# A change to a kernel

A Trainium2 kernel in raw Bass. Each change is traced through the code before it is run; then its result is given, and at the end why.

## The inputs

From the reference program:

~~~python
kernel_name = 'mk_gnn_resnorm_d1_gnn_r8_15c3ff'
~~~

The reference program's inputs, by name, type and shape:

~~~text
x: float32 [1250, 768]
src: int32 [41250]
dst: int32 [41250]
edge_weight1: float32 [41250, 1]
L0_gnn_W_ah: float32 [768, 768]
L0_gnn_b_ah: float32 [768]
L0_gnn_W0: float32 [768, 768]
L0_gnn_a_src0: float32 [4, 192]
L0_gnn_a_dst0: float32 [4, 192]
L0_gnn_b0: float32 [768]
L0_gnn_W1: float32 [768, 768]
L0_gnn_a_src1: float32 [4, 192]
L0_gnn_a_dst1: float32 [4, 192]
L0_gnn_b1: float32 [768]
L0_gnn_W2: float32 [768, 768]
L0_gnn_a_src2: float32 [4, 192]
L0_gnn_a_dst2: float32 [4, 192]
L0_gnn_b2: float32 [768]
L0_gnn_W_out: float32 [2304, 768]
L0_gnn_b_out: float32 [768]
~~~

## The kernel

This version passes the check below. Parts that the changes do not touch are left out, as marked.

~~~python
from contextlib import ExitStack
import concourse.bass as bass
from concourse import mybir
N, D = 1250, 768
LAYERS, HEADS = 3, 4
C = D // HEADS
EDGES = 41250
SLOPE = 0.2
EPS = 1e-05
PT = 125
NT = N // PT
KP = 128
KT = D // KP
LH = LAYERS * HEADS
CK = 3
CHUNKS = EDGES // (PT * CK)
FIELD = 7
DSLOTS = 4
SPARE = 8
AHEAD = CHUNKS + SPARE
BANK = 512
COLS = [(c, min(BANK, N - c)) for c in range(0, N, BANK)]
GROUPS = [(g, min(4, NT - g)) for g in range(0, NT, 4)]
HALF = D // 2
HW = C + 1
PAIRS = LH // 2
HI_FIRST = 3
HEAD_START = 3
FEAT = 6
EARLY = 2
U_AT = 3
PK = 2 * C // KP
OK = LAYERS * KT
PSLOTS = 4
XSLOTS = 2
VSLOTS = 5
NOBODY = -3.0e38
HUGE = 1.0e30
def gnn_program(nc, x, src, dst, W_ah, b_ah, W_all, a_all, b_all, W_out, b_out, out):
    f32, f32r, f16, bf16, i32 = mybir.dt.float32, mybir.dt.float32r, mybir.dt.float16, mybir.dt.bfloat16, mybir.dt.int32
    ALU, ACT, AX = mybir.AluOpType, mybir.ActivationFunctionType, mybir.AxisListType
    ds = bass.ds
    h_dram = nc.dram_tensor("h_dram", (LH, N, C), f32).ap()
    as_dram = nc.dram_tensor("as_dram", (LH, N), f32).ap()
    u_dram = nc.dram_tensor("u_dram", (2 * LH, N), f32).ap()
    xs_dram = nc.dram_tensor("xs_dram", (NT, KP, OK, PT), f32).ap()
    with ExitStack() as ctx:
        def sb(name, shape, dt=f32):
            return ctx.enter_context(nc.sbuf_tensor(name, shape, dt))
        def sem(name):
            return ctx.enter_context(nc.semaphore(name))
        at = {}
        def region(name, words):
            at[name] = -(-nc.sbuf_base // 32) * 32
            return sb(name, [128, words])
        R_CNT = region("R_CNT", NT * N + 4)
        R_CNTT = region("R_CNTT", NT * N + 4)
        R_SMALL = region("R_SMALL", 4072)
        R_HOUT = region("R_HOUT", 2 * D)
        R_X1 = region("R_X1", 7592)
        R_W = region("R_W", OK * D)
        assert at["R_SMALL"] == at["R_CNTT"] + 4 * (NT * N + 4)
        def rounded(name, region, start, shape):
            return nc.alloc_sbuf_tensor_at(name, [128, *shape], f32r, offset=at[region] + 4 * start)
        def view(region, start, rows, shape, dt=f32):
            size = 1
            for s in shape:
                size *= s
            words = size * (2 if dt in (f16, bf16) else 4) // 4
            v = region[0:rows, start:start + words]
            if dt != f32:
                v = v.bitcast(dt)
            names = "abcd"[:len(shape)]
            if len(shape) > 1:
                v = v.rearrange(f"p ({' '.join(names)}) -> p {' '.join(names)}",
                                **dict(zip(names[1:], shape[1:])))
            return v, start + words
        cnt, _ = view(R_CNT, 0, PT, (NT, N))
        cntT, _ = view(R_CNTT, 0, PT, (NT, N))
# ... lines 80 to 86 left out
        x1T, _ = view(R_X1, 0, KP, (KT, N))
        xin, _ = view(R_CNTT, 0, PT, (NT, D))
        Wv, o = view(R_SMALL, 0, KP, (VSLOTS, D))
        Wa, _ = view(R_SMALL, o, KP, (2, C), bf16)
        W_ah_sb, o = view(R_W, 0, KP, (KT, D))
        xT, _ = view(R_W, o, KP, (KT, N))
        W_sb, _ = view(R_W, 0, KP, (LAYERS, KT, D))
        Wo_sb, _ = view(R_W, 0, KP, (OK, D))
        src1h, o = view(R_SMALL, 0, PT, (CK, N), f16)
        dst1h, o = view(R_SMALL, o, PT, (2, CK, 128), f16)
        diag, o = view(R_SMALL, o, PT, (2 * N - PT + 1,), f16)
        nodes, _ = view(R_SMALL, o, PT, (N,), f16)
        dist, _ = view(R_X1, o_dist, PT, (DSLOTS, CK, PT))
        asB, o = view(R_SMALL, 0, PT, (2, N))
        masked, _ = view(R_SMALL, o, PT, (2, N), bf16)
        z, _ = view(R_SMALL, 2 * N, PT, (2, NT, LH))
        uB, o = view(R_CNT, 0, PT, (2, 2, N))
        expo, o = view(R_CNT, o, PT, (XSLOTS, N))
        prob, _ = view(R_CNT, o, PT, (PSLOTS, N))
        hB, _ = view(R_SMALL, 0, PT, (2, NT, HW))
        att, o = view(R_X1, 0, PT, (NT, 2 * C))
        xsT, _ = view(R_X1, o, KP, (PK, N))
        Wo_hi = rounded("Wo_hi", "R_CNTT", 0, (OK, D))
        Wo_lo = rounded("Wo_lo", "R_W", 0, (OK, D))
        xs_first, _ = view(R_CNT, 0, KP, (OK, PT))
        xs_raw = [view(R_CNT, 9508, KP, (OK, PT))[0], view(R_CNT, 2 * N, KP, (OK, PT))[0]]
        xs_hi = [rounded("xs_hi0", "R_X1", 0, (OK, PT)), rounded("xs_hi1", "R_CNT", 5000, (OK, PT))]
        xs_lo = [rounded("xs_lo0", "R_X1", 2256, (OK, PT)), rounded("xs_lo1", "R_CNT", 5000 + 2256, (OK, PT))]
        early = OK - PK
        xres, _ = view(R_HOUT, 0, PT, (2, D))
        yt, o = view(R_SMALL, OK * D - NT * N - 4, PT, (2, D))
        boB, _ = view(R_SMALL, o, PT, (D,))
        yo, _ = view(R_X1, 2 * 2256, PT, (2, D))
        h_outs, _ = view(R_HOUT, 0, 128, (2, D))
        h_out = h_outs[0:PT]
        aB = h_outs
        ident = sb("ident", [128, 128])
        ident16 = diag[:, N - PT:N]
        zero16 = diag[:, 0:PT]
        before = sb("before", [NT, NT])
        u_place = sb("u_place", [128, NT * 2 * LH])
        u = u_place[0:PT].rearrange("p (t h) -> p t h", t=NT)
        V = u_place[:, 0:KT * 2 * LH].rearrange("p (k h) -> p k h", k=KT)
        asad = sb("asad", [PT, NT, 2 * LH])
        s08 = sb("s08", [PT, NT, LH])
        s02 = sb("s02", [PT, NT, LH])
        amax = sb("amax", [PT, NT, LH])
        asadT = h_outs[0:2 * LH].rearrange("p a f -> p (a f)")[:, 0:N]
# ... lines 135 to 143 left out
        mv = sb("mv", [PT, 2, 2])
        rstd = sb("rstd", [PT, 2, 2])
        epsc = sb("epsc", [PT, 1])
        uT, _ = view(R_SMALL, 0, 2 * LH, (N,))
        ps = ctx.enter_context(nc.psum_tensor("ps", [128, 8 * BANK], f32))
        bank = lambda b: ps[:, b * BANK:(b + 1) * BANK]
        def out_at(q, t):
            return t * 256 + (3 * BANK if q == 1 and t >= 4 else 0)
        OWN_FIRST = list(range(4, NT)) + list(range(4))
        names = """edges_in x_in wah_in small_in consts_made edges_f edgesT_ps edgesT_sb reach_sb reachT_ps
            ab_sb rows_ps table_sb xT_ps xT_even xT_odd dst_ready dist_done onehot_ready onehot_free acc_ready acc_free
            v_made x1_ps x1_sb asad_ps asadT_ps asadT_sb as_stored
            cntT_ps cntT_sb masked_done max_made mask_ready scores_ready b_pair_sb uT_ps uT_sb u_stored
            w_in h_ps h_sb x_ready exp_done p_ready p_used hB_ones
            rsum_sb rinv_sb out_evac attT_ps attT_sb xs_stored xs_free u_used wo_in
            first_in late_hi late_lo bo_in wo_hi wo_used wo_lo xs_hi xs_lo res_used y_ps y_sum stat_done std_done yo_ready chain pchain amax_done""".split()
        S = {n: sem(n) for n in names}
        asB_in = [sem("asB_in0"), sem("asB_in1")]
        h_stored = [sem("h_stored0"), sem("h_stored1")]
        uB_in = [sem("uB_in0"), sem("uB_in1")]
# ... lines 164 to 170 left out
        def chunks_of(eng, b):
            v = eng.value_load(table[0:1, ds(b, 1)], min_val=SPARE << 2 * FIELD,
                               max_val=(AHEAD + CHUNKS * NT + 1 << 2 * FIELD) - 1)
            n = 1 << FIELD
            return eng.snap(v % n), eng.snap(v // n % n), eng.snap(v // (n * n))
        @block.sync
        def _(sp):
            sp.dma_start(e_int[:, 0], dst.rearrange("(c k e) -> c k e", k=CK, e=PT)).then_inc(S["edges_in"], 16)
            sp.dma_start(e_int[:, 1], src.rearrange("(c k e) -> c k e", k=CK, e=PT)).then_inc(S["edges_in"], 16)
            sp.dma_start(xin, x.rearrange("(t p) f -> p t f", p=PT)).then_inc(S["x_in"], 16)
            sp.dma_start(W_ah_sb, W_ah.rearrange("(k p) f -> p k f", p=KP)).then_inc(S["wah_in"], 16)
            sp.dma_start(b_ah_sb[:], b_ah).then_inc(S["small_in"], 16)
            sp.dma_start(b_all_sb[:], b_all).then_inc(S["small_in"], 16)
            sp.wait_ge(S["acc_ready"], NT)
            for l in range(LAYERS):
                if l > 0:
                    sp.wait_ge(S["v_made"], 2 * HEADS * KT * l)
                sp.dma_start(aB.rearrange("p w f -> p (w f)"),
                             a_all[l:l + 1].rearrange("l w f -> l (w f)").broadcast_to((KP, 2 * D))).then_inc(a_in[l], 16)
                for k in range(KT):
                    i = KT * l + k
                    if i >= VSLOTS:
                        sp.wait_ge(S["v_made"], 2 * HEADS * (i - VSLOTS + 1))
                    sp.dma_start(Wv[:, i % VSLOTS], W_all[l, k * KP:(k + 1) * KP]).then_inc(wv_in[i % VSLOTS], 16)
            sp.wait_ge(S["x1_ps"], KT)
            for l in range(LAYERS):
                sp.dma_start(W_sb[:, l], W_all[l].rearrange("(k p) f -> p k f", p=KP)).then_inc(S["w_in"], 16)
                if l == 0:
                    sp.wait_ge(S["asadT_sb"], 1)
                    sp.dma_start(as_dram, asadT[0:LH]).then_inc(S["as_stored"], 16)
                    sp.wait_ge(S["as_stored"], 16)
                    for hh in range(2):
                        sp.dma_start(asB[:, hh], as_dram[hh:hh + 1].broadcast_to((PT, N))).then_inc(asB_in[hh], 16)
                if l + 1 < LAYERS:
                    sp.wait_ge(S["w_in"], 16 * (l + 1))
            for hh in range(2, LH):
                sp.wait_ge(S["max_made"], NT * (hh - 1))
                sp.dma_start(asB[:, hh % 2], as_dram[hh:hh + 1].broadcast_to((PT, N))).then_inc(asB_in[hh % 2], 16)
            sp.wait_ge(S["uT_sb"], len(GROUPS))
            sp.dma_start(u_dram, uT).then_inc(S["u_stored"], 16)
            sp.wait_ge(S["u_stored"], 16)
            uu = u_dram.rearrange("(w h) n -> h w n", w=2)
            def load_u(p, q):
                sp.dma_start(uB[:, q], uu[ds(2 * p + q, 1)].broadcast_to((PT, 2, N))).then_inc(uB_in[q], 16)
            def load_h(p, q):
                sp.dma_start(hB[:, q, :, 0:C], h_dram[ds(2 * p + q, 1)].rearrange("o (t n) c -> n (o t) c", n=PT)
                             ).then_inc(hB_in[q], 16)
            for q in range(2):
                load_u(0, q)
            sp.wait_ge(h_stored[0], 16 * (NT // 2 + 1))
            sp.wait_ge(h_stored[1], 16 * (NT // 2 + 1))
            sp.wait_ge(S["hB_ones"], 1)
            for q in range(2):
                load_h(0, q)
            sp.wait_ge(h_stored[0], 16 * (LAYERS * NT // 2 + 1))
            sp.wait_ge(h_stored[1], 16 * (LAYERS * NT // 2 + 1))
            with sp.Fori(1, PAIRS) as p:
                for q in range(2):
                    sp.wait_ge(S["u_used"], 2 * p + q - 1)
                    load_u(p, q)
                    sp.wait_ge(S["p_used"], PSLOTS + NT * (2 * p + q - 1))
                    load_h(p, q)
            sp.wait_ge(S["xs_stored"], 16 * PK * (PAIRS - 1))
            sp.wait_ge(S["u_used"], LH - 1)
            sp.dma_start(xs_first[:, 0:early], xs_dram[0, :, 0:early]).then_inc(S["first_in"], 16)
            sp.wait_ge(S["u_used"], LH)
            sp.dma_start(xs_raw[1][:, 0:early], xs_dram[1, :, 0:early]).then_inc(xs_in[1], 16)
            def load_xs(t):
                if t >= 3:
                    sp.wait_ge(S["xs_hi"], t - 2)
                    sp.wait_ge(S["xs_lo"], t - 2)
                sp.dma_start(xs_raw[t % 2], xs_dram[t]).then_inc(xs_in[t % 2], 16)
            def load_res(t):
                if t >= 2:
                    sp.wait_ge(S["res_used"], t - 1)
                sp.dma_start(xres[:, t % 2], x[t * PT:(t + 1) * PT]).then_inc(res_in[t % 2], 16)
            def store(t):
                sp.wait_ge(S["yo_ready"], t + 1)
                sp.dma_start(out[t * PT:(t + 1) * PT], yo[:, t % 2]).then_inc(out_stored[t % 2], 16)
# ... lines 250 to 265 left out
        def _(pool):
            n = [0]
            def link(ins):
                n[0] += 1
                ins.then_inc(S["pchain"], 1)
                pool.wait_ge(S["pchain"], n[0])
# ... lines 272 to 287 left out
            nc.gpsimd.iota(chunkno[:, 1:2], pattern=[[0, 1]], base=1, channel_multiplier=1,
                           allow_small_or_imprecise_dtypes=True).then_inc(S["consts_made"], 1)
            pool.wait_ge(S["u_stored"], 16)
            nc.gpsimd.memset(hB[:, :, :, C:HW], 1.0).then_inc(S["hB_ones"], 1)
            pool.wait_ge(S["p_used"], PSLOTS + NT)
            pool.dma_start(Wo_sb, W_out.rearrange("(k p) f -> p k f", p=KP)).then_inc(S["wo_in"], 16)
            pool.sem_inc(S["xs_free"], 1)
            with pool.Fori(0, PAIRS) as p:
                for k in range(PK):
                    pool.wait_ge(S["attT_sb"], 9 * p + 3 * k + 4)
                    pool.dma_start(xs_dram.rearrange("t p k n -> p k t n")[:, ds(PK * p + k, 1)],
                                   xsT[:, k].rearrange("p (o t n) -> p o t n", o=1, n=PT)).then_inc(S["xs_stored"], 16)
                pool.wait_ge(S["xs_stored"], 16 * PK * (p + 1))
                pool.sem_inc(S["xs_free"], 1)
        @block.scalar
        def _(act):
# ... lines 304 to 306 left out
            def distances(b, c, g):
                act.wait_ge(S["dst_ready"], g + 1)
                act.wait_ge(S["edgesT_sb"], 2)
                for k in range(CK):
                    nc.scalar.activation(dist[:, ds(g % DSLOTS, 1), k], nodes[:, ds(b * PT, PT)].rearrange("p (o n) -> p o n", o=1),
                                         ACT.Abs, bias=edgeT[:, 0, k, ds(c, 1)], scale=-1.0).then_inc(S["dist_done"], 1)
# ... lines 313 to 325 left out
            def counts_out(b2, half):
                act.wait_ge(S["acc_ready"], 2 * b2 + half + 1)
                nc.scalar.copy(cnt[:, ds(2 * b2 + half, 1)],
                               ps[0:PT, half * 3 * BANK:half * 3 * BANK + N].rearrange("p (o n) -> p o n", o=1)
                               ).then_inc(S["acc_free"], 1)
# ... lines 331 to 339 left out
            for i in range(0, KT * len(GROUPS), 2):
                k, (g, w) = i // len(GROUPS), GROUPS[i % len(GROUPS)]
                act.wait_ge(S["xT_ps"], i + 1)
                nc.scalar.copy(xT[:, k, g * PT:(g + w) * PT], bank(4 + i % 4)[:, 0:w * PT]).then_inc(S["xT_even"], 1)
            act.wait_ge(S["small_in"], 32)
            for step in range(KT * KT):
# ... lines 346 to 350 left out
                if step % KT == KT - 1:
                    m = step // KT
                    act.wait_ge(S["x1_ps"], m + 1)
                    o = (m % 2) * 3 * BANK
                    nc.scalar.activation(x1T[:, m], ps[:, o:o + N], ACT.Relu, bias=b_ah_sb[:, m:m + 1]
                                         ).then_inc(S["x1_sb"], 1)
            act.wait_ge(S["v_made"], 2 * HEADS * KT * LAYERS)
            act.wait_ge(S["asadT_ps"], 1)
            nc.scalar.copy(asadT, ps[0:2 * LH, 0:N]).then_inc(S["asadT_sb"], 1)
            act.wait_ge(S["as_stored"], 16)
            act.wait_ge(S["asad_ps"], 1)
            act.sem_inc(h_stored[0], 16)
            act.sem_inc(h_stored[1], 16)
            def h_tile(l, t):
                act.wait_ge(S["h_ps"], NT * l + t + 1)
                act.wait_ge(h_stored[t % 2], 16 * (NT // 2 * l + t // 2 + 1))
                nc.scalar.copy(h_out[:, t % 2].rearrange("p (c f) -> p c f", c=2),
                               ps[0:PT, (t % 2) * 2 * BANK:(t % 2 + 1) * 2 * BANK]
                               .rearrange("p (c f) -> p c f", c=2)[:, :, 0:HALF]).then_inc(S["h_sb"], 1)
                act.wait_ge(S["h_sb"], NT * l + t + 3)
                act.dma_start(h_dram.rearrange("(l h) n c -> n l h c", l=LAYERS)[t * PT:(t + 1) * PT, ds(l, 1)],
                              h_out[:, t % 2].rearrange("p (o h c) -> p o h c", o=1, h=HEADS)
                              ).then_inc(h_stored[t % 2], 16)
            def exp_tile(p, r):
                p, r = p + r // (2 * NT), r % (2 * NT)
                n = 2 * NT * p + r
                act.wait_ge(S["x_ready"], n + 1)
                act.wait_ge(S["p_used"], n + 1)
                act.wait_ge(S["scores_ready"], 1)
                nc.scalar.activation(prob[:, r % PSLOTS], expo[:, r % XSLOTS], ACT.Exp,
                                     bias=s02[:, r % NT, ds(2 * p + r // NT, 1)]).then_inc(S["exp_done"], 1)
            act.sem_inc(S["exp_done"], XSLOTS)
            act.sem_inc(S["out_evac"], NT + 1)
            act.sem_inc(S["attT_sb"], 1)
            with act.Fori(0, LAYERS - 1) as l:
                for t in range(NT):
                    h_tile(l, t)
            for t in range(NT):
                h_tile(LAYERS - 1, t)
                if t >= NT - PSLOTS // 2:
                    exp_tile(0, 2 * (t - (NT - PSLOTS // 2)))
                    exp_tile(0, 2 * (t - (NT - PSLOTS // 2)) + 1)
                if t == U_AT:
                    for i, (g, w) in enumerate(GROUPS):
                        act.wait_ge(S["uT_ps"], i + 1)
                        nc.scalar.copy(uT[:, g * PT:(g + w) * PT], bank(5 + i)[0:2 * LH, 0:w * PT]
                                       ).then_inc(S["uT_sb"], 1)
            def head_out(p, q):
                act.wait_ge(S["rinv_sb"], 2 * p + q + 1)
                if q == 0:
                    act.wait_ge(S["attT_ps"], 9 * p + 1)
                for t in range(NT):
                    o = out_at(q, t)
                    nc.scalar.activation(att[:, t, q * C:(q + 1) * C], ps[0:PT, o:o + C], ACT.Copy,
                                         scale=rinv[:, q, t:t + 1]).then_inc(S["out_evac"], 1)
            def features(p, k):
                if k == 0:
                    act.wait_ge(S["xs_free"], p + 1)
                    nc.scalar.copy(b_pair[:], b_all_sb[:, ds(PK * p, PK)]).then_inc(S["b_pair_sb"], 1)
                    act.wait_ge(S["b_pair_sb"], p + 1)
                for i, (g, w) in enumerate(GROUPS):
                    act.wait_ge(S["attT_ps"], 9 * p + 3 * k + i + 2)
                    nc.scalar.activation(xsT[:, k, g * PT:(g + w) * PT], bank(5 + i)[:, 0:w * PT], ACT.Relu,
                                         bias=b_pair[:, k:k + 1]).then_inc(S["attT_sb"], 1)
            def pair(p, last):
                for r in range(NT, 2 * NT if last else 3 * NT):
                    exp_tile(p, r)
                    if r == NT + EARLY:
                        head_out(p, 0)
                    if r == 2 * NT + EARLY:
                        head_out(p, 1)
                    if not last and r >= 3 * NT - PK:
                        features(p, r - (3 * NT - PK))
                if last:
                    act.wait_ge(S["p_ready"], LH * NT)
                    act.wait_ge(S["wo_in"], 16)
                    for k in range(HI_FIRST):
                        round_wo(k)
                    head_out(p, 1)
                    for k in range(PK):
                        features(p, k)
            def round_wo(k):
                nc.scalar.copy(Wo_hi[:, k], Wo_sb[:, k]).then_inc(S["wo_hi"], 1)
            for r in range(PSLOTS, NT):
                exp_tile(0, r)
            with act.Fori(0, PAIRS - 1) as p:
                pair(p, False)
            pair(PAIRS - 1, True)
            act.wait_ge(xs_in[1], 16)
            act.wait_ge(S["p_used"], PSLOTS + LH * NT)
            nc.scalar.copy(xs_hi[1][:, 0:early], xs_raw[1][:, 0:early]).then_inc(S["xs_hi"], 1)
            act.wait_ge(S["attT_sb"], 9 * PAIRS + 1)
            nc.scalar.copy(xs_hi[1][:, early:OK], xsT[:, :, PT:2 * PT]).then_inc(S["late_hi"], 1)
            for k in range(HI_FIRST, OK):
                round_wo(k)
            for t in range(NT):
                if 2 <= t + 1 < NT:
# ... lines 448 to 450 left out
                    act.wait_ge(xs_in[(t + 1) % 2], 16 * ((t + 2) // 2 if t % 2 == 0 else (t + 1) // 2))
                    nc.scalar.copy(xs_hi[(t + 1) % 2][:], xs_raw[(t + 1) % 2]).then_inc(S["xs_hi"], 1)
                act.wait_ge(S["stat_done"], t + 1)
                nc.scalar.activation(rstd[:, t % 2, 0:1], mv[:, t % 2, 1:2], ACT.Sqrt, bias=epsc[:, 0:1]).then_inc(S["std_done"], 1)
        @block.vector
        def _(dve):
            n = [0]
            def link(ins):
                n[0] += 1
                ins.then_inc(S["chain"], 1)
                dve.wait_ge(S["chain"], n[0])
# ... lines 462 to 504 left out
            for i in range(1, KT * len(GROUPS), 2):
                k, (g, w) = i // len(GROUPS), GROUPS[i % len(GROUPS)]
                dve.wait_ge(S["xT_ps"], i + 1)
                nc.vector.tensor_copy(xT[:, k, g * PT:(g + w) * PT], bank(4 + i % 4)[:, 0:w * PT]).then_inc(S["xT_odd"], 1)
            for l in range(LAYERS):
                dve.wait_ge(a_in[l], 16)
                for k in range(KT):
                    i = KT * l + k
                    dve.wait_ge(wv_in[i % VSLOTS], 16 * (i // VSLOTS + 1))
                    for w in range(2):
                        for h in range(HEADS):
                            m = 2 * HEADS * i + HEADS * w + h
                            col = w * LH + l * HEADS + h
                            if m >= 2:
                                dve.wait_ge(S["v_made"], m - 1)
                            nc.vector.tensor_tensor_reduce(out=Wa[:, m % 2], in0=Wv[:, i % VSLOTS, h * C:(h + 1) * C],
                                                           in1=aB[:, w, h * C:(h + 1) * C], scale=1.0, scalar=0.0,
                                                           op0=ALU.mult, op1=ALU.add, accum_out=V[:, k, col:col + 1]
                                                           ).then_inc(S["v_made"], 1)
            dve.wait_ge(S["cntT_ps"], NT * len(GROUPS))
            for b in range(NT):
                nc.vector.tensor_scalar(cnt[:, b], cnt[:, b], 0.0, NOBODY, ALU.is_equal, ALU.mult
                                        ).then_inc(S["mask_ready"], 1)
            dve.wait_ge(S["asad_ps"], 1)
            link(nc.vector.tensor_copy(asad[:], bank(7)[0:PT, 0:NT * 2 * LH].rearrange("p (t h) -> p t h", t=NT)))
            nc.vector.tensor_scalar(s08[:], asad[:, :, 0:LH], 1.0 - SLOPE, None, ALU.mult)
            link(nc.vector.tensor_scalar(s02[:], asad[:, :, 0:LH], SLOPE, None, ALU.mult))
            dve.sem_inc(S["scores_ready"], 1)
            dve.wait_ge(S["mask_ready"], NT)
            for hh in range(LH):
                dve.wait_ge(asB_in[hh % 2], 16 * (hh // 2 + 1))
                for b in range(NT):
                    i = NT * hh + b
                    if i >= 2:
                        dve.wait_ge(S["max_made"], i - 1)
                    nc.vector.tensor_tensor_reduce(out=masked[:, i % 2], in0=cnt[:, b], in1=asB[:, hh % 2], scale=1.0,
                                                   scalar=NOBODY, op0=ALU.add, op1=ALU.max,
                                                   accum_out=amax[:, b, hh:hh + 1]).then_inc(S["max_made"], 1)
            dve.wait_ge(S["max_made"], LH * NT)
            ad = asad[:, :, LH:2 * LH]
            link(nc.vector.tensor_tensor(z[:, 0], amax[:], ad, ALU.add))
# ... lines 546 to 550 left out
            dve.sem_inc(S["amax_done"], 1)
            def exponent_tile(p, r):
# ... lines 553 to 555 left out
                if r % NT == 0:
                    dve.wait_ge(uB_in[q], 16 * p + 16)
                dve.wait_ge(S["exp_done"], n + 1)
                nc.vector.scalar_tensor_tensor(out=expo[:, r % XSLOTS], in0=uB[:, q, 0],
                                               scalar=s08[:, r % NT, ds(2 * p + q, 1)], in1=uB[:, q, 1],
                                               op0=ALU.add, op1=ALU.max).then_inc(S["x_ready"], 1)
                if r % NT == NT - 1:
                    dve.wait_ge(S["x_ready"], n + 1)
                    dve.sem_inc(S["u_used"], 1)
            def weight_tile(p, r):
                p, r = p + r // (2 * NT), r % (2 * NT)
                dve.wait_ge(S["exp_done"], 2 * NT * p + r + XSLOTS + 1)
                nc.vector.scalar_tensor_tensor(out=prob[:, r % PSLOTS], in0=prob[:, r % PSLOTS], scalar=HUGE,
                                               in1=cntT[:, r % NT], op0=ALU.min, op1=ALU.mult
                                               ).then_inc(S["p_ready"], 1)
            def invert(p, q):
                dve.wait_ge(S["p_used"], 2 * NT * p + NT * (q + 1) + PSLOTS)
                dve.wait_ge(S["out_evac"], NT * (2 * p + q + 1) + 1)
                for t0, t1 in ((0, 4), (4, NT)):
                    o = out_at(q, t0)
                    ins = nc.vector.tensor_scalar(rsum[:, q, t0:t1], ps[0:PT, o:o + (t1 - t0) * 256]
                                                  .rearrange("p (t w) -> p t w", w=256)[:, :, C], 1e-16, None, ALU.add)
                ins.then_inc(S["rsum_sb"], 1)
                dve.wait_ge(S["rsum_sb"], 2 * p + q + 1)
                nc.vector.reciprocal(rinv[:, q], rsum[:, q]).then_inc(S["rinv_sb"], 1)
            def pair(p, last):
                for r in range(EARLY + 1, (2 * NT if last else 2 * NT + EARLY + 1)):
                    if not (last and r + XSLOTS >= 2 * NT):
                        exponent_tile(p, r + XSLOTS)
                    weight_tile(p, r)
                    if r == NT + EARLY:
                        invert(p, 0)
                invert(p, 1)
# ... lines 589 to 596 left out
            def rest_wo(k):
                dve.wait_ge(S["wo_hi"], k + 1)
                dve.wait_ge(S["wo_used"], k + 1)
                nc.vector.tensor_tensor(Wo_lo[:, k], Wo_sb[:, k], Wo_hi[:, k].bitcast(f32), ALU.subtract
                                        ).then_inc(S["wo_lo"], 1)
            def rest_xs(t):
                dve.wait_ge(S["xs_hi"], t)
                nc.vector.tensor_tensor(xs_lo[t % 2][:], xs_raw[t % 2], xs_hi[t % 2][:].bitcast(f32), ALU.subtract
                                        ).then_inc(S["xs_lo"], 1)
# ... lines 606 to 642 left out
        def _(pe):
# ... lines 644 to 701 left out
            for m in range(KT):
                if m >= 2:
                    pe.wait_ge(S["x1_sb"], m - 1)
                for k in range(KT):
# ... lines 706 to 709 left out
                    if k == KT - 1:
                        ins.then_inc(S["x1_ps"], 1)
                    step = KT * m + k
                    if step < NT * len(GROUPS):
# ... lines 714 to 719 left out
                        ins.then_inc(S["cntT_ps"], 1)
            pe.wait_ge(S["x1_sb"], KT)
            pe.wait_ge(S["v_made"], 2 * HEADS * KT * LAYERS)
            for k in range(KT):
                for o, w in COLS:
                    ins = mm(ps[0:2 * LH, o:o + w], V[:, k], x1T[:, k, o:o + w], start=(k == 0), stop=(k == KT - 1))
            ins.then_inc(S["asadT_ps"], 1)
            pe.wait_ge(S["cntT_sb"], NT * len(GROUPS))
            pe.wait_ge(S["asadT_sb"], 1)
            for t in range(NT):
                ins = nc.tensor.transpose(bank(7)[0:PT, t * 2 * LH:(t + 1) * 2 * LH], asadT[:, t * PT:(t + 1) * PT],
                                          ident[0:2 * LH, 0:2 * LH])
            ins.then_inc(S["asad_ps"], 1)
            pe.sem_inc(S["h_sb"], 2)
            pe.sem_inc(S["p_used"], PSLOTS)
            def h_layer(l, last):
                pe.wait_ge(S["w_in"], 16 * (l + 1))
                for t in range(NT):
                    pe.wait_ge(S["h_sb"], NT * l + t + 1)
                    for k in range(KT):
                        for c in range(2):
                            o = (t % 2 * 2 + c) * BANK
                            ins = mm(ps[0:PT, o:o + HALF].rearrange("p (o f) -> p o f", o=1), x1T[:, k, t * PT:(t + 1) * PT],
                                     W_sb[:, ds(l, 1), k, c * HALF:(c + 1) * HALF],
                                     start=(k == 0), stop=(k == KT - 1))
                    ins.then_inc(S["h_ps"], 1)
                    if last and t == U_AT:
                        pe.wait_ge(S["amax_done"], 1)
                        for i, (g, w) in enumerate(GROUPS):
                            for tt in range(w):
                                ins = nc.tensor.transpose(bank(5 + i)[0:2 * LH, tt * PT:(tt + 1) * PT], u[:, g + tt],
                                                          ident[0:PT, 0:PT])
                            ins.then_inc(S["uT_ps"], 1)
            with pe.Fori(0, LAYERS - 1) as l:
                h_layer(l, False)
            h_layer(LAYERS - 1, True)
            pe.wait_ge(S["uT_sb"], len(GROUPS))
            pe.wait_ge(S["h_sb"], 2 + LAYERS * NT)
            pe.sem_inc(S["attT_ps"], 1)
            def tile(p, r):
                p, r = p + r // (2 * NT), r % (2 * NT)
                q, j = r // NT, r % NT
                if j == 0:
                    pe.wait_ge(hB_in[q], 16 * p + 16)
                pe.wait_ge(S["p_ready"], 2 * NT * p + r + 1)
                for t in OWN_FIRST:
                    if j == 0 and t == 4:
                        pe.wait_ge(S["out_evac"], NT * (2 * p + q) + 1)
                        if q == 1:
                            pe.wait_ge(S["attT_sb"], 9 * p + 1)
                    if j == 0 and t in (0, 2):
                        pe.wait_ge(S["out_evac"], NT * (2 * p + q) + t + 3)
                    o = out_at(q, t)
                    ins = mm(ps[0:PT, o:o + HW], prob[:, r % PSLOTS, t * PT:(t + 1) * PT], hB[:, q, j],
                             start=(j == 0 and t % 2 == 0), stop=(j == NT - 1), skip_group_check=True)
                ins.then_inc(S["p_used"], 1)
            def features(p, k):
                if k == 0:
                    pe.wait_ge(S["out_evac"], NT * (2 * p + 3) + 1)
                for i, (g, w) in enumerate(GROUPS):
                    if k > 0:
                        pe.wait_ge(S["attT_sb"], 9 * p + 3 * (k - 1) + i + 2)
                    else:
                        pe.wait_ge(S["attT_sb"], 9 * p + 1)
                    for t in range(w):
                        ins = nc.tensor.transpose(bank(5 + i)[:, t * PT:(t + 1) * PT],
                                                  att[:, g + t, k * KP:(k + 1) * KP], ident[0:PT, 0:PT])
                    ins.then_inc(S["attT_ps"], 1)
            def pair(p, last):
                for r in range(FEAT, 2 * NT if last else 2 * NT + FEAT):
                    tile(p, r)
                    if r >= 2 * NT + FEAT - PK:
                        features(p, r - (2 * NT + FEAT - PK))
# ... lines 793 to 832 left out
_OUT = (N, D)
def kernel(**inputs):
# ... lines 835 to 852 left out
    args = [nc.dram_tensor(k, v.shape, mybir.dt.from_np(v.dtype), kind="ExternalInput").ap()
            for k, v in arrays.items()]
    args.append(nc.dram_tensor("out_0", _OUT, mybir.dt.float32, kind="ExternalOutput").ap())
# ... lines 856 to 859 left out
~~~

## The check

Each version is built for the chip and then run in the instruction-level simulator with its race detector on. The run must end, and the outputs must be finite and agree with the reference within bounds. A version can fail by a data race, a semaphore race, a deadlock, NaN or inf, wrong values, a read of memory that it has not written, or a refusal by the build. The simulator fills memory that was never written with NaN and refuses most reads of bytes that still belong to an earlier tile.

## Change 1, to the kernel above

~~~diff
--- before.py
+++ after.py
@@ -24,6 +24,7 @@
 HALF = D // 2
 HW = C + 1
 PAIRS = LH // 2
+PARTS = 2 * LAYERS
 HI_FIRST = 3
 HEAD_START = 3
 FEAT = 6
@@ -40,7 +41,7 @@
     f32, f32r, f16, bf16, i32 = mybir.dt.float32, mybir.dt.float32r, mybir.dt.float16, mybir.dt.bfloat16, mybir.dt.int32
     ALU, ACT, AX = mybir.AluOpType, mybir.ActivationFunctionType, mybir.AxisListType
     ds = bass.ds
-    h_dram = nc.dram_tensor("h_dram", (LH, N, C), f32).ap()
+    h_dram = nc.dram_tensor("h_dram", (N, LH, C), f32).ap()
     as_dram = nc.dram_tensor("as_dram", (LH, N), f32).ap()
     u_dram = nc.dram_tensor("u_dram", (2 * LH, N), f32).ap()
     xs_dram = nc.dram_tensor("xs_dram", (NT, KP, OK, PT), f32).ap()
@@ -60,6 +61,8 @@
         R_X1 = region("R_X1", 7592)
         R_W = region("R_W", OK * D)
         assert at["R_SMALL"] == at["R_CNTT"] + 4 * (NT * N + 4)
+        def up8(words):
+            return -(-words // 8) * 8
         def rounded(name, region, start, shape):
             return nc.alloc_sbuf_tensor_at(name, [128, *shape], f32r, offset=at[region] + 4 * start)
         def view(region, start, rows, shape, dt=f32):
@@ -90,33 +93,43 @@
         Wa, _ = view(R_SMALL, o, KP, (2, C), bf16)
         W_ah_sb, o = view(R_W, 0, KP, (KT, D))
         xT, _ = view(R_W, o, KP, (KT, N))
-        W_sb, _ = view(R_W, 0, KP, (LAYERS, KT, D))
         Wo_sb, _ = view(R_W, 0, KP, (OK, D))
         src1h, o = view(R_SMALL, 0, PT, (CK, N), f16)
         dst1h, o = view(R_SMALL, o, PT, (2, CK, 128), f16)
         diag, o = view(R_SMALL, o, PT, (2 * N - PT + 1,), f16)
         nodes, _ = view(R_SMALL, o, PT, (N,), f16)
         dist, _ = view(R_X1, o_dist, PT, (DSLOTS, CK, PT))
-        asB, o = view(R_SMALL, 0, PT, (2, N))
-        masked, _ = view(R_SMALL, o, PT, (2, N), bf16)
-        z, _ = view(R_SMALL, 2 * N, PT, (2, NT, LH))
-        uB, o = view(R_CNT, 0, PT, (2, 2, N))
-        expo, o = view(R_CNT, o, PT, (XSLOTS, N))
-        prob, _ = view(R_CNT, o, PT, (PSLOTS, N))
+        mask, o = view(R_W, 0, PT, (NT, N), bf16)
+        asB, o_slot = view(R_W, o, PT, (2, N))
+        masked, _ = view(R_SMALL, KT * HALF, PT, (2, N), bf16)
+        z, _ = view(R_SMALL, KT * HALF + N, PT, (2, NT, LH))
+        uT, _ = view(R_SMALL, KT * HALF, 2 * LH, (N,))
+        x1_hi = rounded("x1_hi", "R_CNT", 0, (KT, N))
+        x1_lo = rounded("x1_lo", "R_X1", 0, (KT, N))
+        w_raw, _ = view(R_SMALL, 0, KP, (KT, HALF))
+        wb = up8(o_slot)
+        Wl_hi = [rounded("Wl_hi0", "R_CNT", up8(KT * N), (KT, HALF)), rounded("Wl_hi1", "R_W", wb, (KT, HALF))]
+        Wl_lo = [rounded("Wl_lo0", "R_CNT", up8(KT * N) + KT * HALF, (KT, HALF)),
+                 rounded("Wl_lo1", "R_W", wb + KT * HALF, (KT, HALF))]
+        uB1, o = view(R_CNT, 0, PT, (2, N))
+        prob, o = view(R_CNT, o, PT, (PSLOTS, N))
+        uB0, o = view(R_CNT, o, PT, (2, N))
+        uB = [uB0, uB1]
+        expo, _ = view(R_CNT, o, PT, (XSLOTS, N))
         hB, _ = view(R_SMALL, 0, PT, (2, NT, HW))
         att, o = view(R_X1, 0, PT, (NT, 2 * C))
         xsT, _ = view(R_X1, o, KP, (PK, N))
         Wo_hi = rounded("Wo_hi", "R_CNTT", 0, (OK, D))
         Wo_lo = rounded("Wo_lo", "R_W", 0, (OK, D))
-        xs_first, _ = view(R_CNT, 0, KP, (OK, PT))
-        xs_raw = [view(R_CNT, 9508, KP, (OK, PT))[0], view(R_CNT, 2 * N, KP, (OK, PT))[0]]
-        xs_hi = [rounded("xs_hi0", "R_X1", 0, (OK, PT)), rounded("xs_hi1", "R_CNT", 5000, (OK, PT))]
-        xs_lo = [rounded("xs_lo0", "R_X1", 2256, (OK, PT)), rounded("xs_lo1", "R_CNT", 5000 + 2256, (OK, PT))]
+        xs_first, _ = view(R_CNT, KT * N, KP, (OK, PT))
+        xs_raw = [view(R_CNT, KT * N + OK * PT, KP, (OK, PT))[0], view(R_CNT, 0, KP, (OK, PT))[0]]
+        xs_hi = [rounded("xs_hi0", "R_X1", 0, (OK, PT)), rounded("xs_hi1", "R_CNT", up8(2 * N), (OK, PT))]
+        xs_lo = [rounded("xs_lo0", "R_X1", up8(OK * PT), (OK, PT)), rounded("xs_lo1", "R_CNT", up8(2 * N) + up8(OK * PT), (OK, PT))]
         early = OK - PK
         xres, _ = view(R_HOUT, 0, PT, (2, D))
         yt, o = view(R_SMALL, OK * D - NT * N - 4, PT, (2, D))
         boB, _ = view(R_SMALL, o, PT, (D,))
-        yo, _ = view(R_X1, 2 * 2256, PT, (2, D))
+        yo, _ = view(R_X1, 2 * up8(OK * PT), PT, (2, D))
         h_outs, _ = view(R_HOUT, 0, 128, (2, D))
         h_out = h_outs[0:PT]
         aB = h_outs
@@ -144,7 +157,6 @@
         mv = sb("mv", [PT, 2, 2])
         rstd = sb("rstd", [PT, 2, 2])
         epsc = sb("epsc", [PT, 1])
-        uT, _ = view(R_SMALL, 0, 2 * LH, (N,))
         ps = ctx.enter_context(nc.psum_tensor("ps", [128, 8 * BANK], f32))
         bank = lambda b: ps[:, b * BANK:(b + 1) * BANK]
         def out_at(q, t):
@@ -152,9 +164,9 @@
         OWN_FIRST = list(range(4, NT)) + list(range(4))
         names = """edges_in x_in wah_in small_in consts_made edges_f edgesT_ps edgesT_sb reach_sb reachT_ps
             ab_sb rows_ps table_sb xT_ps xT_even xT_odd dst_ready dist_done onehot_ready onehot_free acc_ready acc_free
-            v_made x1_ps x1_sb asad_ps asadT_ps asadT_sb as_stored
+            v_made x1_ps x1_sb asad_ps asadT_sb as_stored
             cntT_ps cntT_sb masked_done max_made mask_ready scores_ready b_pair_sb uT_ps uT_sb u_stored
-            w_in h_ps h_sb x_ready exp_done p_ready p_used hB_ones
+            x1_hi x1_lo x1_used w_in w_hi w_lo h_ps h_sb x_ready exp_done p_ready p_used hB_ones
             rsum_sb rinv_sb out_evac attT_ps attT_sb xs_stored xs_free u_used wo_in
             first_in late_hi late_lo bo_in wo_hi wo_used wo_lo xs_hi xs_lo res_used y_ps y_sum stat_done std_done yo_ready chain pchain amax_done""".split()
         S = {n: sem(n) for n in names}
@@ -192,36 +204,47 @@
                     if i >= VSLOTS:
                         sp.wait_ge(S["v_made"], 2 * HEADS * (i - VSLOTS + 1))
                     sp.dma_start(Wv[:, i % VSLOTS], W_all[l, k * KP:(k + 1) * KP]).then_inc(wv_in[i % VSLOTS], 16)
+            def load_w(n):
+                if n > 0:
+                    sp.wait_ge(S["w_lo"], n)
+                sp.dma_start(w_raw, W_all[n // 2].rearrange("(k p) f -> p k f", p=KP)
+                             [:, :, n % 2 * HALF:(n % 2 + 1) * HALF]).then_inc(S["w_in"], 16)
+            def load_as(hh):
+                if hh >= 2:
+                    sp.wait_ge(S["max_made"], NT * (hh - 1))
+                sp.dma_start(asB[:, hh % 2], as_dram[hh:hh + 1].broadcast_to((PT, N))).then_inc(asB_in[hh % 2], 16)
+            sp.wait_ge(S["v_made"], 2 * HEADS * KT * LAYERS)
+            load_w(0)
             sp.wait_ge(S["x1_ps"], KT)
-            for l in range(LAYERS):
-                sp.dma_start(W_sb[:, l], W_all[l].rearrange("(k p) f -> p k f", p=KP)).then_inc(S["w_in"], 16)
-                if l == 0:
-                    sp.wait_ge(S["asadT_sb"], 1)
-                    sp.dma_start(as_dram, asadT[0:LH]).then_inc(S["as_stored"], 16)
-                    sp.wait_ge(S["as_stored"], 16)
-                    for hh in range(2):
-                        sp.dma_start(asB[:, hh], as_dram[hh:hh + 1].broadcast_to((PT, N))).then_inc(asB_in[hh], 16)
-                if l + 1 < LAYERS:
-                    sp.wait_ge(S["w_in"], 16 * (l + 1))
+            sp.wait_ge(S["asadT_sb"], 1)
+            sp.dma_start(as_dram, asadT[0:LH]).then_inc(S["as_stored"], 16)
+            load_w(1)
+            sp.wait_ge(S["as_stored"], 16)
+            load_as(0)
+            load_as(1)
+            load_w(2)
             for hh in range(2, LH):
-                sp.wait_ge(S["max_made"], NT * (hh - 1))
-                sp.dma_start(asB[:, hh % 2], as_dram[hh:hh + 1].broadcast_to((PT, N))).then_inc(asB_in[hh % 2], 16)
+                load_as(hh)
+                if hh % 2 and 2 + hh // 2 < PARTS:
+                    load_w(2 + hh // 2)
             sp.wait_ge(S["uT_sb"], len(GROUPS))
             sp.dma_start(u_dram, uT).then_inc(S["u_stored"], 16)
             sp.wait_ge(S["u_stored"], 16)
             uu = u_dram.rearrange("(w h) n -> h w n", w=2)
             def load_u(p, q):
-                sp.dma_start(uB[:, q], uu[ds(2 * p + q, 1)].broadcast_to((PT, 2, N))).then_inc(uB_in[q], 16)
+                sp.dma_start(uB[q], uu[ds(2 * p + q, 1)].broadcast_to((PT, 2, N))).then_inc(uB_in[q], 16)
             def load_h(p, q):
-                sp.dma_start(hB[:, q, :, 0:C], h_dram[ds(2 * p + q, 1)].rearrange("o (t n) c -> n (o t) c", n=PT)
+                sp.dma_start(hB[:, q, :, 0:C].rearrange("n t (o c) -> n t o c", o=1), h_dram.rearrange("(t n) h c -> n t h c", n=PT)[:, :, ds(2 * p + q, 1)]
                              ).then_inc(hB_in[q], 16)
-            for q in range(2):
-                load_u(0, q)
+            sp.wait_ge(S["h_ps"], NT * (PARTS - 1))
+            load_u(0, 0)
             sp.wait_ge(h_stored[0], 16 * (NT // 2 + 1))
             sp.wait_ge(h_stored[1], 16 * (NT // 2 + 1))
             sp.wait_ge(S["hB_ones"], 1)
             for q in range(2):
                 load_h(0, q)
+            sp.wait_ge(S["h_ps"], NT * PARTS)
+            load_u(0, 1)
             sp.wait_ge(h_stored[0], 16 * (LAYERS * NT // 2 + 1))
             sp.wait_ge(h_stored[1], 16 * (LAYERS * NT // 2 + 1))
             with sp.Fori(1, PAIRS) as p:
@@ -288,6 +311,7 @@
             nc.gpsimd.iota(chunkno[:, 1:2], pattern=[[0, 1]], base=1, channel_multiplier=1,
                            allow_small_or_imprecise_dtypes=True).then_inc(S["consts_made"], 1)
             pool.wait_ge(S["u_stored"], 16)
+            pool.wait_ge(S["w_lo"], PARTS)
             nc.gpsimd.memset(hB[:, :, :, C:HW], 1.0).then_inc(S["hB_ones"], 1)
             pool.wait_ge(S["p_used"], PSLOTS + NT)
             pool.dma_start(Wo_sb, W_out.rearrange("(k p) f -> p k f", p=KP)).then_inc(S["wo_in"], 16)
@@ -354,23 +378,37 @@
                     o = (m % 2) * 3 * BANK
                     nc.scalar.activation(x1T[:, m], ps[:, o:o + N], ACT.Relu, bias=b_ah_sb[:, m:m + 1]
                                          ).then_inc(S["x1_sb"], 1)
+            def round_w(n, slot):
+                act.wait_ge(S["w_in"], 16 * n + 16)
+                nc.scalar.copy(Wl_hi[slot][:], w_raw).then_inc(S["w_hi"], 1)
+            act.wait_ge(S["mask_ready"], NT - KT)
+            round_w(0, 0)
+            for m in range(KT):
+                act.wait_ge(S["mask_ready"], NT - KT + m + 1)
+                nc.scalar.copy(x1_hi[:, m], x1T[:, m]).then_inc(S["x1_hi"], 1)
             act.wait_ge(S["v_made"], 2 * HEADS * KT * LAYERS)
-            act.wait_ge(S["asadT_ps"], 1)
+            act.wait_ge(S["x1_used"], KT)
             nc.scalar.copy(asadT, ps[0:2 * LH, 0:N]).then_inc(S["asadT_sb"], 1)
             act.wait_ge(S["as_stored"], 16)
             act.wait_ge(S["asad_ps"], 1)
             act.sem_inc(h_stored[0], 16)
             act.sem_inc(h_stored[1], 16)
-            def h_tile(l, t):
-                act.wait_ge(S["h_ps"], NT * l + t + 1)
-                act.wait_ge(h_stored[t % 2], 16 * (NT // 2 * l + t // 2 + 1))
-                nc.scalar.copy(h_out[:, t % 2].rearrange("p (c f) -> p c f", c=2),
-                               ps[0:PT, (t % 2) * 2 * BANK:(t % 2 + 1) * 2 * BANK]
-                               .rearrange("p (c f) -> p c f", c=2)[:, :, 0:HALF]).then_inc(S["h_sb"], 1)
-                act.wait_ge(S["h_sb"], NT * l + t + 3)
-                act.dma_start(h_dram.rearrange("(l h) n c -> n l h c", l=LAYERS)[t * PT:(t + 1) * PT, ds(l, 1)],
-                              h_out[:, t % 2].rearrange("p (o h c) -> p o h c", o=1, h=HEADS)
-                              ).then_inc(h_stored[t % 2], 16)
+            def h_part(l, c, last):
+                for t in range(NT):
+                    i, slot = 5 * c + t // 2, (5 * c + t // 2) % 2
+                    act.wait_ge(S["h_ps"], NT * (2 * l + c) + t + 1)
+                    if t % 2 == 0:
+                        act.wait_ge(h_stored[slot], 16 * (NT // 2 * l + i // 2 + 1))
+                    nc.scalar.copy(h_out[:, slot, t % 2 * HALF:(t % 2 + 1) * HALF],
+                                   bank((2 * c + t) % 4)[0:PT, 0:HALF]).then_inc(S["h_sb"], 1)
+                    if t % 2:
+                        act.wait_ge(S["h_sb"], NT * (2 * l + c) + t + 5)
+                        act.dma_start(h_dram.rearrange("(t p) (m h) c -> p t m (h c)", p=PT, h=2)
+                                      [:, t - 1:t + 1, ds(2 * l + c, 1)],
+                                      h_out[:, slot].rearrange("p (t o f) -> p t o f", t=2, o=1)
+                                      ).then_inc(h_stored[slot], 16)
+                    if t == 0 and not (last and c == 1):
+                        round_w(2 * l + c + 1, 1 - c)
             def exp_tile(p, r):
                 p, r = p + r // (2 * NT), r % (2 * NT)
                 n = 2 * NT * p + r
@@ -383,18 +421,13 @@
             act.sem_inc(S["out_evac"], NT + 1)
             act.sem_inc(S["attT_sb"], 1)
             with act.Fori(0, LAYERS - 1) as l:
-                for t in range(NT):
-                    h_tile(l, t)
-            for t in range(NT):
-                h_tile(LAYERS - 1, t)
-                if t >= NT - PSLOTS // 2:
-                    exp_tile(0, 2 * (t - (NT - PSLOTS // 2)))
-                    exp_tile(0, 2 * (t - (NT - PSLOTS // 2)) + 1)
-                if t == U_AT:
-                    for i, (g, w) in enumerate(GROUPS):
-                        act.wait_ge(S["uT_ps"], i + 1)
-                        nc.scalar.copy(uT[:, g * PT:(g + w) * PT], bank(5 + i)[0:2 * LH, 0:w * PT]
-                                       ).then_inc(S["uT_sb"], 1)
+                for c in range(2):
+                    h_part(l, c, False)
+            for c in range(2):
+                h_part(LAYERS - 1, c, True)
+            for i, (g, w) in enumerate(GROUPS):
+                act.wait_ge(S["uT_ps"], i + 1)
+                nc.scalar.copy(uT[:, g * PT:(g + w) * PT], bank(5 + i)[0:2 * LH, 0:w * PT]).then_inc(S["uT_sb"], 1)
             def head_out(p, q):
                 act.wait_ge(S["rinv_sb"], 2 * p + q + 1)
                 if q == 0:
@@ -431,7 +464,7 @@
                         features(p, k)
             def round_wo(k):
                 nc.scalar.copy(Wo_hi[:, k], Wo_sb[:, k]).then_inc(S["wo_hi"], 1)
-            for r in range(PSLOTS, NT):
+            for r in range(NT):
                 exp_tile(0, r)
             with act.Fori(0, PAIRS - 1) as p:
                 pair(p, False)
@@ -522,22 +555,37 @@
                                                            op0=ALU.mult, op1=ALU.add, accum_out=V[:, k, col:col + 1]
                                                            ).then_inc(S["v_made"], 1)
             dve.wait_ge(S["cntT_ps"], NT * len(GROUPS))
-            for b in range(NT):
-                nc.vector.tensor_scalar(cnt[:, b], cnt[:, b], 0.0, NOBODY, ALU.is_equal, ALU.mult
+            dve.wait_ge(S["x1_ps"], KT)
+            for b in list(range(KT, NT)) + list(range(KT)):
+                nc.vector.tensor_scalar(mask[:, b], cnt[:, b], 0.0, NOBODY, ALU.is_equal, ALU.mult
                                         ).then_inc(S["mask_ready"], 1)
+            def rest_w(n):
+                dve.wait_ge(S["w_hi"], n + 1)
+                nc.vector.tensor_tensor(Wl_lo[n % 2][:], w_raw, Wl_hi[n % 2][:].bitcast(f32), ALU.subtract
+                                        ).then_inc(S["w_lo"], 1)
+            rest_w(0)
+            for m in range(KT):
+                dve.wait_ge(S["x1_hi"], m + 1)
+                dve.wait_ge(S["x1_used"], m + 1)
+                nc.vector.tensor_tensor(x1_lo[:, m], x1T[:, m], x1_hi[:, m].bitcast(f32), ALU.subtract
+                                        ).then_inc(S["x1_lo"], 1)
             dve.wait_ge(S["asad_ps"], 1)
             link(nc.vector.tensor_copy(asad[:], bank(7)[0:PT, 0:NT * 2 * LH].rearrange("p (t h) -> p t h", t=NT)))
             nc.vector.tensor_scalar(s08[:], asad[:, :, 0:LH], 1.0 - SLOPE, None, ALU.mult)
             link(nc.vector.tensor_scalar(s02[:], asad[:, :, 0:LH], SLOPE, None, ALU.mult))
             dve.sem_inc(S["scores_ready"], 1)
             dve.wait_ge(S["mask_ready"], NT)
+            dve.wait_ge(S["v_made"], 2 * HEADS * KT * LAYERS)
+            rest_w(1)
             for hh in range(LH):
                 dve.wait_ge(asB_in[hh % 2], 16 * (hh // 2 + 1))
+                if hh % 2 == 0 and 0 < hh // 2 < PARTS - 1:
+                    rest_w(hh // 2 + 1)
                 for b in range(NT):
                     i = NT * hh + b
                     if i >= 2:
                         dve.wait_ge(S["max_made"], i - 1)
-                    nc.vector.tensor_tensor_reduce(out=masked[:, i % 2], in0=cnt[:, b], in1=asB[:, hh % 2], scale=1.0,
+                    nc.vector.tensor_tensor_reduce(out=masked[:, i % 2], in0=mask[:, b], in1=asB[:, hh % 2], scale=1.0,
                                                    scalar=NOBODY, op0=ALU.add, op1=ALU.max,
                                                    accum_out=amax[:, b, hh:hh + 1]).then_inc(S["max_made"], 1)
             dve.wait_ge(S["max_made"], LH * NT)
@@ -556,8 +604,8 @@
                 if r % NT == 0:
                     dve.wait_ge(uB_in[q], 16 * p + 16)
                 dve.wait_ge(S["exp_done"], n + 1)
-                nc.vector.scalar_tensor_tensor(out=expo[:, r % XSLOTS], in0=uB[:, q, 0],
-                                               scalar=s08[:, r % NT, ds(2 * p + q, 1)], in1=uB[:, q, 1],
+                nc.vector.scalar_tensor_tensor(out=expo[:, r % XSLOTS], in0=uB[q][:, 0],
+                                               scalar=s08[:, r % NT, ds(2 * p + q, 1)], in1=uB[q][:, 1],
                                                op0=ALU.add, op1=ALU.max).then_inc(S["x_ready"], 1)
                 if r % NT == NT - 1:
                     dve.wait_ge(S["x_ready"], n + 1)
@@ -723,38 +771,40 @@
             for k in range(KT):
                 for o, w in COLS:
                     ins = mm(ps[0:2 * LH, o:o + w], V[:, k], x1T[:, k, o:o + w], start=(k == 0), stop=(k == KT - 1))
-            ins.then_inc(S["asadT_ps"], 1)
+                ins.then_inc(S["x1_used"], 1)
             pe.wait_ge(S["cntT_sb"], NT * len(GROUPS))
             pe.wait_ge(S["asadT_sb"], 1)
             for t in range(NT):
                 ins = nc.tensor.transpose(bank(7)[0:PT, t * 2 * LH:(t + 1) * 2 * LH], asadT[:, t * PT:(t + 1) * PT],
                                           ident[0:2 * LH, 0:2 * LH])
             ins.then_inc(S["asad_ps"], 1)
-            pe.sem_inc(S["h_sb"], 2)
+            pe.sem_inc(S["h_sb"], 4)
             pe.sem_inc(S["p_used"], PSLOTS)
-            def h_layer(l, last):
-                pe.wait_ge(S["w_in"], 16 * (l + 1))
+            pe.wait_ge(S["x1_hi"], KT)
+            pe.wait_ge(S["x1_lo"], KT)
+            def h_part(l, c):
+                pe.wait_ge(S["w_hi"], 2 * l + c + 1)
+                pe.wait_ge(S["w_lo"], 2 * l + c + 1)
                 for t in range(NT):
-                    pe.wait_ge(S["h_sb"], NT * l + t + 1)
+                    pe.wait_ge(S["h_sb"], NT * (2 * l + c) + t + 1)
                     for k in range(KT):
-                        for c in range(2):
-                            o = (t % 2 * 2 + c) * BANK
-                            ins = mm(ps[0:PT, o:o + HALF].rearrange("p (o f) -> p o f", o=1), x1T[:, k, t * PT:(t + 1) * PT],
-                                     W_sb[:, ds(l, 1), k, c * HALF:(c + 1) * HALF],
-                                     start=(k == 0), stop=(k == KT - 1))
+                        for n, (xx, ww) in enumerate(((x1_hi, Wl_hi), (x1_hi, Wl_lo), (x1_lo, Wl_hi))):
+                            ins = mm(bank((2 * c + t) % 4)[0:PT, 0:HALF], xx[:, k, t * PT:(t + 1) * PT], ww[c][:, k],
+                                     start=(k == 0 and n == 0), stop=(k == KT - 1 and n == 2))
                     ins.then_inc(S["h_ps"], 1)
-                    if last and t == U_AT:
-                        pe.wait_ge(S["amax_done"], 1)
-                        for i, (g, w) in enumerate(GROUPS):
-                            for tt in range(w):
-                                ins = nc.tensor.transpose(bank(5 + i)[0:2 * LH, tt * PT:(tt + 1) * PT], u[:, g + tt],
-                                                          ident[0:PT, 0:PT])
-                            ins.then_inc(S["uT_ps"], 1)
             with pe.Fori(0, LAYERS - 1) as l:
-                h_layer(l, False)
-            h_layer(LAYERS - 1, True)
+                for c in range(2):
+                    h_part(l, c)
+            for c in range(2):
+                h_part(LAYERS - 1, c)
+            pe.wait_ge(S["amax_done"], 1)
+            for i, (g, w) in enumerate(GROUPS):
+                for tt in range(w):
+                    ins = nc.tensor.transpose(bank(5 + i)[0:2 * LH, tt * PT:(tt + 1) * PT], u[:, g + tt],
+                                              ident[0:PT, 0:PT])
+                ins.then_inc(S["uT_ps"], 1)
             pe.wait_ge(S["uT_sb"], len(GROUPS))
-            pe.wait_ge(S["h_sb"], 2 + LAYERS * NT)
+            pe.wait_ge(S["h_sb"], 4 + PARTS * NT)
             pe.sem_inc(S["attT_ps"], 1)
             def tile(p, r):
                 p, r = p + r // (2 * NT), r % (2 * NT)
~~~

### Trace

1. The diff, hunk by hunk.
- `PARTS = 6`; `h_dram` becomes (N, LH, C); `up8` rounds word counts.
- Views: `mask` (bf16) and `asB` go to R_W. `masked`, `z` and `uT` go to R_SMALL from word 2304, with `w_raw` at 0. `x1_hi` goes to R_CNT and `x1_lo` over `x1T`. `Wl_hi/lo` get two slots. `uB`, `prob`, `expo` and the `xs_*` views in R_CNT move.
- Semaphores: `asadT_ps` goes; `x1_hi x1_lo x1_used w_hi w_lo` come.
- SP: `load_w`, `load_as`, and new gates on `load_u`. Pool: the ones also wait on `w_lo`.
- ACT: `round_w`, the `x1_hi` copies, `h_part`; uT copies after the parts.
- DVE: mask order 6..9, 0..5; `rest_w`; `x1_lo`.
- PE: `x1_used`, three-product `h_part`, uT transposes last.

2. Space in words.
- R_W: mask 0..6250, asB 6250..8750, Wl_hi1 8752..11056, Wl_lo1 11056..13360, of 13824.
- R_CNT: x1_hi 0..7500, Wl_hi0 7504..9808, Wl_lo0 9808..12112, of 12504.
- R_SMALL: w_raw 0..2304, masked 2304..3554, z 3554..3794, of 4072.
- Later R_CNT: uB1 0..2500, prob ..7500, uB0 ..10000, expo ..12500.
All fit, and `up8` gives the 32-byte starts of the rounded tensors.

3. Does `mask` overwrite xT or W_ah while PE reads them? W_ah holds 0..4608 and xT 4608..12108. DVE now has `dve.wait_ge(S["x1_ps"], KT)` before the first mask. asB is loaded by SP after the same count, and slot 1 of Wl is written much later. Closed.

4. Do `x1_hi` and Wl slot 0 overwrite cnt too soon? Wl_hi0 covers parts of cnt 6 and 7; the wait is `mask_ready >= 4`, and the first four masks are 6, 7, 8, 9. For m=0 the wait is 5, which is cnt 0; for m=5 it is 10, which is cnt 5. PE's reads of cnt ended before `cntT_ps` reached 30. The write after read is ordered.

5. Who wrote what the `x1_hi` copies read? `nc.scalar.copy(x1_hi[:, m], x1T[:, m])` reads `x1T`, written by `nc.scalar.activation(x1T[:, m], ...).then_inc(S["x1_sb"], 1)` on the same engine. Is a wait between them present, directly or through others? ACT's waits before the copies are `mask_ready` and `w_in`.
- `mask_ready` comes from DVE, which waited for `x1_ps >= 6`. PE, before m=5, waited `x1_sb >= m - 1 = 4`. So x1T 0..3 are known written.
- `w_in` comes from SP behind `v_made`, which DVE produces without any `x1_sb`.
- `pe.wait_ge(S["x1_sb"], KT)` stands after the x1 loop. It feeds `x1_used`, which ACT awaits only after all six copies.
So for x1T[:, 4] and x1T[:, 5] no semaphore joins the write to the read.

6. Can the left-out ACT lines of the step loop supply it? They stand before the m=5 activation of step 35, so none can wait for that activation's completion. The block from there to the copies is printed whole. The gap for m=5 stands.

7. Does ACT's queue order suffice? The Trainium skill's "VectorE: DVE Perf Modes" says a same-engine read-after-write needs a semaphore, and it names a ScalarE accumulator output read stale by the next op. It also says one intervening op removed the staleness in the measured cases. Here several copies lie between, so on silicon the value is probably right. For a detector that takes order from semaphores it is still unordered. The kernel treats ACT that way elsewhere: `act.wait_ge(S["attT_sb"], 9 * PAIRS + 1)` before reading its own xsT, and `act.wait_ge(S["b_pair_sb"], p + 1)` before its own b_pair.

8. Is `x1_lo` over x1T safe? DVE waits `x1_hi >= m+1` and `x1_used >= m+1`; the second comes after all three column matmuls of block m and carries `x1_sb` 6. Safe.

9. Weight pipeline.
- Part 0: load_w(0), ACT w_hi=1, DVE w_lo=1; SP load_w(1) awaits w_lo 1.
- ACT round_w(1) runs after h_ps 1, then DVE rest_w(1), then SP load_w(2).
- Middle: DVE hh=4 runs rest_w(3); load_w(3) was issued after load_as(3), once w_lo was 3 from hh=2.
- Last: load_w(5) at hh=7, rest_w(5) at hh=8. hh=9 would ask for 6 and is excluded.
No cycle. Slot reuse: round_w(n) follows the first h_ps of part n-1, so PE has finished part n-2.

10. PSUM banks for h. Tile i uses bank i mod 4, since (2c+t)%4 equals (10c+t)%4. PE awaits h_sb i+1 with 4 preset, so copy i-4 is done. The last wait, 4+60, agrees. uT uses banks 5..7 after `amax_done`, and bank 7's asad was read before that.

11. h stores. i runs 0..9 per layer, five per slot; the wait is 16*(5l+i//2+1) with 16 preset. The wait h_sb `NT * (2 * l + c) + t + 5` covers both halves before the DMA. The last total of 16*16 matches SP. Part 2l+c holds heads 2(2l+c) and the next, which `(m h)` with h=2 addresses; `load_h` reads the same (N, LH, C) layout.

12. Reuse after h. load_u(0,0) waits h_ps 50, the end of part 4, the last user of slot 0; uB0 starts at 7500 where x1_hi ends. load_u(0,1) and the prob writes come after h_ps 60. hB ones wait for uT stored and w_lo 6. xs_first (7500..9750) meets only uB0, free at u_used 11; xs_raw[1] meets uB1, free at 12. exponent_tile is partly left out; its printed waits agree.

13. Legality. f32r operands are paired with f32r; each output is 384 columns in one bank. -3e38 fits bf16, and 0 stays 0, so the maxima are unchanged. `accum_out` remains fp32.

14. Weighing. Space, counts, banks and weight slots close. One access does not: ACT's read of x1T[:, 5] (and, on the printed lines, x1T[:, 4]) after its own write, with no wait on `x1_sb`. It lacks ordering on every schedule, and no printed line supplies it. The forecast is a race report on x1T; the doubt is whether same-engine order at this distance is accepted, in which case the version passes.

Verdict before the run: it fails with a data race (chance of passing: 30 in 100).

### Result

The version failed with a data race.

~~~text
RaceCondition: Single-core race (core 0)
READ(R_X1) without proper synchronization with prior op WRITE(R_X1) which is Activation instruction #560, but this READ is only synchronized with Activation instructions through #557.
Prior Instruction I-1139 : ACT Activation wait:S[x1_ps]>=5 out=[dt.float32@R_X1_set+5000:[[7592, 128], [1, 1250]]] in=[dt.float32@ps_set:[[4096, 128], [1, 1250]], dt.float32@b_ah_sb_set+4:[[6, 128], [1, 1]], 1, 0] func=ActivationFunctionType.Relu  update:S[x1_sb]++1
Current Instruction I-1154 : ACT TensorCopy wait:S[mask_ready]>=9 out=[dt.float32r@x1_hi_49_set+5000:[[7500, 128], [1, 1250]]] in=[dt.float32@R_X1_set+5000:[[7592, 128], [1, 1250]]]  update:S[x1_hi]++1
~~~

## Trying a fix

Step 5 found this fault. The current copy waits mask_ready>=9 and reads at +5000, so it is m = 4; the prior Relu waits x1_ps>=5 and writes that block. One ACT wait for x1_sb 6 before the copies also covers m = 5.

~~~diff
--- before.py
+++ after.py
@@ -384,4 +384,5 @@
             act.wait_ge(S["mask_ready"], NT - KT)
             round_w(0, 0)
+            act.wait_ge(S["x1_sb"], KT)
             for m in range(KT):
                 act.wait_ge(S["mask_ready"], NT - KT + m + 1)
~~~

The six Relu instructions raise x1_sb to exactly 6, and all stand before the new wait on ACT, so it joins every write of x1T to its copy and cannot deadlock. No count or address changes. The doubt lies in what the early stop may have hidden: the moved R_CNT views against left-out loads, or the strided h_dram accesses. The printed waits for weights, scores and stores recount cleanly, so a pass is likelier than not. Chance of passing: 77 in 100.

The patched version passed the check.

The run confirms that the one wait closes the reported gap and that no fault hidden behind it shows in the simulator; the patched version was not run on a chip. The patch cures the fault. All of the change is kept. It orders slightly more than the race needs: the copies of blocks 0 to 3 now wait for the last two Relu completions as well, and the copy of block 4 for the last one, which a wait for `m + 1` inside the loop would avoid.

## Why change 1 failed

The rule that decides the case is the checker's: a read of what the same engine wrote needs a wait that the write's completion feeds, directly or through other engines, or an explicit drain. The Trainium skill's VectorE page agrees that a same-engine read-after-write needs a semaphore.

Before the change the printed reads of `x1T` were PE's, behind `pe.wait_ge(S["x1_sb"], KT)`. That wait did not cover the new reads on ACT.

On a chip `round_w(0, 0)` and earlier copies lie between, so harm is unlikely; not run.

The trace in hindsight. The forecast was right, and step 5 decided it. Step 6 could not exclude a wait for block 4 in the left-out lines of the step loop; the message shows that none covers it. Step 7's doubt, whether distance on one engine is accepted, is settled for the checker: it is not. The chip side stays not run. Step 12 rested partly on `exponent_tile`, whose first lines are left out; the patched version keeps that code, and its pass supports the step in the simulator.

To carry over. When a change makes an engine read back a buffer that it wrote itself and that only another engine read before, look for a wait on the write's own completion count, and compute how far indirect waits reach: here a double-buffering wait stopped two blocks short.
